# Start-up path of the decoder: staging of the first weight slices, order of the early DMAs, and placement of the value-output product and its rounding

A Trainium2 kernel in raw Bass, reviewed for correctness before it was run.

## The reference

~~~python
import numpy as np
import jax
import jax.numpy as jnp
def _softmax(x, axis=-1):
    return jax.nn.softmax(x, axis=axis)
def _gelu(x):
    return jax.nn.gelu(x, approximate=True)
def _silu(x):
    return jax.nn.silu(x)
def _sigmoid(x):
    return jax.nn.sigmoid(x)
def _layernorm(x, axis=-1, eps=1e-05):
    m = jnp.mean(x, axis=axis, keepdims=True)
    v = jnp.var(x, axis=axis, keepdims=True)
    return (x - m) / jnp.sqrt(v + eps)
def _scatter_add(tgt, idx, src, axis=0):
    return tgt.at[idx].add(src)
def _segment_sum(src, seg, n):
    return jax.ops.segment_sum(src, seg, n)
kernel_name = 'mk_decoder_postln_d1_seqx_r8_68d850'
def setup_inputs(seed: int=0):
    np.random.seed(seed)
    _w = jnp.asarray
    def _rec_inputs():
        import jax
        import jax.numpy as jnp
        _rk = jax.random.key(seed)
        x = -0.0002928 + 1 * jax.random.normal(jax.random.fold_in(_rk, 1), (64, 64, 128), jnp.float32)
        _lenS = 64 - jax.random.randint(jax.random.fold_in(_rk, 7), (64,), 0, max(1, 64 // 4) + 1, jnp.int32)
        _lenS2 = 64 - jax.random.randint(jax.random.fold_in(_rk, 8), (64,), 0, max(1, 64 // 4) + 1, jnp.int32)
        _ctx_768P = jax.random.normal(jax.random.fold_in(_rk, 11), (64, 16, 96), jnp.float32)
        _ctx_768c = jax.random.dirichlet(jax.random.fold_in(_rk, 511), 0.3 * jnp.ones((16,), jnp.float32), (64, 64))
        _ctx_768t = jnp.einsum('bsk,bkd->bsd', _ctx_768c, _ctx_768P)
        _ctx_768t = _ctx_768t * jax.lax.rsqrt(jnp.mean(jnp.square(_ctx_768t)) + 1e-12) * 0.953939
        ctx_768 = -0.00055796 + 0.999787 * (_ctx_768t + 0.3 * jax.random.normal(jax.random.fold_in(_rk, 611), (64, 64, 96), jnp.float32))
        return (x, ctx_768)
    x, ctx_768 = _rec_inputs()
    def _L0_attn_setup():
        import jax, jax.numpy as jnp
        import numpy as np
        DIM = 128
        HEADS = 16
        DIM_HEAD = 64
        SCALE = 16.0
        EPS = 1e-05
        def layernorm(x, g):
            mean = jnp.mean(x, axis=-1, keepdims=True)
            var = jnp.var(x, axis=-1, keepdims=True)
            return (x - mean) * jax.lax.rsqrt(var + EPS) * g
        def l2norm(t):
            return t / jnp.maximum(jnp.linalg.norm(t, axis=-1, keepdims=True), 1e-12)
        key = jax.random.key(seed)
        ks = jax.random.split(key, 5)
        inner = HEADS * DIM_HEAD
        x = jax.random.normal(ks[0], (2, 256, DIM), dtype=jnp.float32)
        Wq = jax.random.normal(ks[1], (inner, DIM), dtype=jnp.float32) * 0.02
        Wkv = jax.random.normal(ks[2], (2 * DIM_HEAD, DIM), dtype=jnp.float32) * 0.02
        Wout = jax.random.normal(ks[3], (DIM, inner), dtype=jnp.float32) * 0.02
        g1 = jnp.ones((DIM,), dtype=jnp.float32)
        g2 = jnp.ones((DIM,), dtype=jnp.float32)
        return {'x': x, 'g1': g1, 'Wq': Wq, 'Wkv': Wkv, 'Wout': Wout, 'g2': g2}
    _L0_attn_all = _L0_attn_setup()
    _L0_attn_in = {k: v for k, v in _L0_attn_all.items() if k in ('g1', 'Wq', 'Wkv', 'Wout', 'g2')}
    del _L0_attn_all
    def _L0_xattn_setup():
        import jax, jax.numpy as jnp
        import numpy as np
        HEADS = 16
        DIM_HEAD = 64
        key = jax.random.key(seed)
        ks = jax.random.split(key, 7)
        b, n, m = (2, 256, 128)
        query_dim, context_dim = (128, 96)
        inner = HEADS * DIM_HEAD
        s_q = 1.0 / np.sqrt(query_dim)
        s_c = 1.0 / np.sqrt(context_dim)
        s_i = 1.0 / np.sqrt(inner)
        return {'x': jax.random.normal(ks[0], (b, n, query_dim), jnp.float32), 'context': jax.random.normal(ks[1], (b, m, context_dim), jnp.float32), 'Wq': jax.random.normal(ks[2], (query_dim, inner), jnp.float32) * s_q, 'Wk': jax.random.normal(ks[3], (context_dim, inner), jnp.float32) * s_c, 'Wv': jax.random.normal(ks[4], (context_dim, inner), jnp.float32) * s_c, 'Wo': jax.random.normal(ks[5], (inner, query_dim), jnp.float32) * s_i, 'bo': jax.random.normal(ks[6], (query_dim,), jnp.float32) * 0.01}
    _L0_xattn_all = _L0_xattn_setup()
    _L0_xattn_in = {k: v for k, v in _L0_xattn_all.items() if k in ('Wq', 'Wk', 'Wv', 'Wo', 'bo')}
    del _L0_xattn_all
    def _L0_ffn_setup():
        import jax, jax.numpy as jnp
        import numpy as np
        D, H, N, K = (128, 256, 8, 2)
        B, S = (4, 256)
        key = jax.random.key(seed)
        ks = jax.random.split(key, 4)
        x = jax.random.normal(ks[0], (B, S, D), dtype=jnp.float32)
        Wr = jax.random.normal(ks[1], (N, D), dtype=jnp.float32) / np.sqrt(D)
        br = jnp.zeros((N,), jnp.float32)
        Wl1 = jax.random.normal(ks[2], (N, D, 2 * H), dtype=jnp.float32) / np.sqrt(D)
        bl1 = jnp.zeros((N, 2 * H), jnp.float32)
        Wl2 = jax.random.normal(ks[3], (N, H, D), dtype=jnp.float32) / np.sqrt(H)
        bl2 = jnp.zeros((N, D), jnp.float32)
        biases_N = jnp.zeros((N,), jnp.float32)
        return {'x': x, 'Wr': Wr, 'br': br, 'Wl1': Wl1, 'bl1': bl1, 'Wl2': Wl2, 'bl2': bl2, 'biases_N': biases_N}
    _L0_ffn_all = _L0_ffn_setup()
    _L0_ffn_in = {k: v for k, v in _L0_ffn_all.items() if k in ('Wr', 'br', 'Wl1', 'bl1', 'Wl2', 'bl2', 'biases_N')}
    del _L0_ffn_all
    return {'x': x, 'ctx_768': ctx_768, 'L0_attn_g1': _L0_attn_in['g1'], 'L0_attn_Wq': _L0_attn_in['Wq'], 'L0_attn_Wkv': _L0_attn_in['Wkv'], 'L0_attn_Wout': _L0_attn_in['Wout'], 'L0_attn_g2': _L0_attn_in['g2'], 'L0_xattn_Wq': _L0_xattn_in['Wq'], 'L0_xattn_Wk': _L0_xattn_in['Wk'], 'L0_xattn_Wv': _L0_xattn_in['Wv'], 'L0_xattn_Wo': _L0_xattn_in['Wo'], 'L0_xattn_bo': _L0_xattn_in['bo'], 'L0_ffn_Wr': _L0_ffn_in['Wr'], 'L0_ffn_br': _L0_ffn_in['br'], 'L0_ffn_Wl1': _L0_ffn_in['Wl1'], 'L0_ffn_bl1': _L0_ffn_in['bl1'], 'L0_ffn_Wl2': _L0_ffn_in['Wl2'], 'L0_ffn_bl2': _L0_ffn_in['bl2'], 'L0_ffn_biases_N': _L0_ffn_in['biases_N']}
def reference(x, ctx_768, L0_attn_g1, L0_attn_Wq, L0_attn_Wkv, L0_attn_Wout, L0_attn_g2, L0_xattn_Wq, L0_xattn_Wk, L0_xattn_Wv, L0_xattn_Wo, L0_xattn_bo, L0_ffn_Wr, L0_ffn_br, L0_ffn_Wl1, L0_ffn_bl1, L0_ffn_Wl2, L0_ffn_bl2, L0_ffn_biases_N):
    import jax
    import jax.numpy as jnp
    def _L0_attn_ref(x, g1, Wq, Wkv, Wout, g2):
        import jax, jax.numpy as jnp
        import numpy as np
        DIM = 128
        HEADS = 16
        DIM_HEAD = 64
        SCALE = 16.0
        EPS = 1e-05
        def layernorm(x, g):
            mean = jnp.mean(x, axis=-1, keepdims=True)
            var = jnp.var(x, axis=-1, keepdims=True)
            return (x - mean) * jax.lax.rsqrt(var + EPS) * g
        def l2norm(t):
            return t / jnp.maximum(jnp.linalg.norm(t, axis=-1, keepdims=True), 1e-12)
        b, n, _ = x.shape
        xn = layernorm(x, g1)
        q = xn @ Wq.T
        kv = xn @ Wkv.T
        k, v = (kv[..., :DIM_HEAD], kv[..., DIM_HEAD:])
        q = q.reshape(b, n, HEADS, DIM_HEAD).transpose(0, 2, 1, 3)
        q = q * SCALE
        q, k = (l2norm(q), l2norm(k))
        srt = np.sqrt(SCALE).astype(np.float32)
        q, k = (q * srt, k * srt)
        sim = jnp.einsum('bhid,bjd->bhij', q, k)
        max_neg = -jnp.finfo(sim.dtype).max
        causal_mask = jnp.triu(jnp.ones((n, n), dtype=bool), 1)
        sim = jnp.where(causal_mask, max_neg, sim)
        attn = jax.nn.softmax(sim.astype(jnp.float32), axis=-1).astype(sim.dtype)
        out = jnp.einsum('bhij,bjd->bhid', attn, v)
        out = out.transpose(0, 2, 1, 3).reshape(b, n, HEADS * DIM_HEAD)
        out = out @ Wout.T
        return layernorm(out, g2)
    def _L0_xattn_ref(x, context, Wq, Wk, Wv, Wo, bo):
        import jax, jax.numpy as jnp
        import numpy as np
        HEADS = 16
        DIM_HEAD = 64
        b, n, _ = x.shape
        h, d = (HEADS, DIM_HEAD)
        scale = d ** (-0.5)
        q = (x @ Wq).reshape(b, n, h, d).transpose(0, 2, 1, 3)
        k = (context @ Wk).reshape(b, -1, h, d).transpose(0, 2, 1, 3)
        v = (context @ Wv).reshape(b, -1, h, d).transpose(0, 2, 1, 3)
        sim = jnp.einsum('bhid,bhjd->bhij', q, k) * scale
        attn = jax.nn.softmax(sim, axis=-1)
        out = jnp.einsum('bhij,bhjd->bhid', attn, v)
        out = out.transpose(0, 2, 1, 3).reshape(b, n, h * d)
        return out @ Wo + bo
    def _L0_ffn_ref(x, Wr, br, Wl1, bl1, Wl2, bl2, biases_N):
        import jax, jax.numpy as jnp
        import numpy as np
        D, H, N, K = (128, 256, 8, 2)
        B, S = (4, 256)
        Bb, Ss, Dd = x.shape
        scores_BSN = jnp.einsum('bsd,nd->bsn', x, Wr) + br
        w_BSN = jax.nn.softmax(scores_BSN, axis=-1)
        _, idx_BSK = jax.lax.top_k(scores_BSN + biases_N[None, None, :], K)
        val_BSK = jnp.take_along_axis(w_BSN, idx_BSK, axis=-1)
        val_BSK = val_BSK / jnp.sum(val_BSK, axis=-1, keepdims=True)
        M = Bb * Ss
        x_MD = x.reshape(M, Dd)
        idx_MK = idx_BSK.reshape(M, K)
        val_MK = val_BSK.reshape(M, K)
        h_NM2H = jnp.einsum('md,ndh->nmh', x_MD, Wl1) + bl1[:, None, :]
        a_NMH, b_NMH = (h_NM2H[..., :H], h_NM2H[..., H:])
        y_NMD = jnp.einsum('nmh,nhd->nmd', jax.nn.silu(a_NMH) * b_NMH, Wl2) + bl2[:, None, :]
        ew_MN = jnp.zeros((M, N), x.dtype)
        ew_MN = ew_MN.at[jnp.arange(M)[:, None], idx_MK].set(val_MK)
        y_MD = jnp.einsum('mn,nmd->md', ew_MN, y_NMD)
        return y_MD.reshape(Bb, Ss, Dd)
    x = _layernorm(x + _L0_attn_ref(x, L0_attn_g1, L0_attn_Wq, L0_attn_Wkv, L0_attn_Wout, L0_attn_g2), axis=-1)
    x = _layernorm(x + _L0_xattn_ref(x, ctx_768, L0_xattn_Wq, L0_xattn_Wk, L0_xattn_Wv, L0_xattn_Wo, L0_xattn_bo), axis=-1)
    x = _layernorm(x + _L0_ffn_ref(x, L0_ffn_Wr, L0_ffn_br, L0_ffn_Wl1, L0_ffn_bl1, L0_ffn_Wl2, L0_ffn_bl2, L0_ffn_biases_N), axis=-1)
    return x
_drawn_inputs = setup_inputs
def setup_inputs(seed=0):
    import zlib
    import numpy as np
    out = dict(_drawn_inputs(seed))
    spreads = {'L0_attn_g1': (1.0, 0.2),
     'L0_attn_g2': (1.0, 0.2),
     'L0_ffn_br': (0.0, 0.1),
     'L0_ffn_bl1': (0.0, 0.1),
     'L0_ffn_bl2': (0.0, 0.1),
     'L0_ffn_biases_N': (0.0, 0.1)}
    factors = {}
    for name, (base, spread) in spreads.items():
        noise = np.random.default_rng([zlib.crc32(name.encode()), seed]).standard_normal(out[name].shape)
        drawn = base * np.exp(spread * noise) if base else spread * noise
        out[name] = jnp.asarray(drawn.astype(out[name].dtype))
    for name, factor in factors.items():
        out[name] = (out[name] * factor).astype(out[name].dtype)
    return out
~~~

## The kernel before

This version passed the check below.

Parts that the change does not touch are left out, as marked.

~~~python
from contextlib import ExitStack
import concourse.bass as bass
from concourse import mybir
F32 = mybir.dt.float32
F32R = mybir.dt.float32r
BF16 = mybir.dt.bfloat16
ALU = mybir.AluOpType
ACT = mybir.ActivationFunctionType
AX = mybir.AxisListType
P = 128
D = 128
SEQ = 64
PB = P // SEQ
HEADS = 16
DH = 64
NBLK = HEADS * DH // P
HBLK = NBLK // 2
EPS = 1e-5
FUTURE = -32768.0
def later(t, n):
    return t >= n if isinstance(t, int) else True
def decoder(nc, x, ctxT, g1, wqT, wkvT, woutT, g2, xwq, xwk, xwvT, xwo, bo, wrT, br, wl1, bl1, wl2, bl2, bN, out):
    TOK = x.shape[0]
    T = TOK // P
    CD = ctxT.shape[0]
    NE = wrT.shape[1]
    HID = wl2.shape[2] * P
    NH = HID // P
    GT = 4
    G = T // GT
    GN = GT * P
    W = NBLK * P
    HW = W // 2
    NVO = HEADS * D // HW
    HVO = HEADS // NVO
    ctx = ExitStack()
    with ctx:
        def sb(name, shape, dt=F32):
            return ctx.enter_context(nc.sbuf_tensor(name, shape, dt))
        def sem(name):
            return ctx.enter_context(nc.semaphore(name))
        bank = [ctx.enter_context(nc.psum_tensor(f"bank{i}", [P, 512], F32)) for i in range(8)]
# ... lines 43 to 71 left out
        X = sb("X", [P, T, D])
# ... lines 73 to 89 left out
        QT = sb("QT", [P, 2, NBLK, P])
        KBD = sb("KBD", [P, 2, PB, NBLK, P])
        VBD = sb("VBD", [P, 2, PB, NBLK, P])
        PR = sb("PR", [P, 2, W])
        PT = sb("PT", [P, W])
        OT = sb("OT", [P, NBLK, P])
        L = sb("L", [P, HEADS])
# ... lines 97 to 135 left out
        yo = wide[:, 0:2 * GT * D].rearrange("p (b a d) -> p b a d", b=2, a=GT)
        block = ctx.enter_context(nc.Block())
        x_first, x_rest = sem("x_first"), sem("x_rest")
        w_self, w_vo, w_cross, w_ffn = sem("w_self"), sem("w_vo"), sem("w_cross"), sem("w_ffn")
        staged, split, consts = sem("staged"), sem("split"), sem("consts")
        zeroed = sem("zeroed")
        slices = []
        for c in range(2):
            slices.append((wqT[:, c * HW:(c + 1) * HW], P, wq_hi[:, c * HW:(c + 1) * HW], wq_lo[:, c * HW:(c + 1) * HW]))
        for n in range(NE):
            slices.append((wl1[:, n, :], P, wl1_hi[:, n, :], wl1_lo[:, n, :]))
        SELF_SPLITS, ALL_SPLITS = 2, len(slices)
        a = {n: sem("a_" + n) for n in (
            "stats", "aggr", "var", "rstd", "xn", "xT_ps", "xT", "xhi", "xlo", "kv", "q", "sq", "vS", "v", "ssq", "pow",
            "cap", "qn", "kn", "knT", "kbd", "qT_ps", "qT", "s", "exp", "sum", "rl", "norm", "pT_ps", "pT",
            "o", "oT", "y", "yS", "y1", "y2", "y3", "yrstd", "yn", "yr", "z1", "z2", "z3", "zrstd", "x1")}
        b = {n: sem("b_" + n) for n in (
            "ctx", "chi", "clo", "xs", "xT_ps", "xT", "q", "qT", "k", "kbd", "u", "u_act", "u_dve", "vo_even", "vo", "vo_hi", "vo_lo", "norm", "s", "max", "sub", "exp",
            "zero", "sum", "rl", "pT_ps", "pT", "y", "r", "rb", "z1", "z2", "z3", "zrstd", "x2")}
        f = {n: sem("f_" + n) for n in (
            "xs", "xT_ps", "xT", "xhi", "xlo", "sc_ps", "sc", "scb", "top", "topi", "topf", "sel1", "sel", "smax",
            "sh", "ex", "exs", "es", "er", "ew", "ewT_ps", "ewT", "bias", "init", "w1", "silu", "g", "w2", "acc",
            "st", "mv", "ve", "rstd", "yo", "out")}
        def pipeline(eng, body, first, last):
            for i in range(first):
# ... lines 161 to 166 left out
        A_FIRST, B_FIRST = 6, 4
# ... lines 168 to 175 left out
        def dve_wait(sem_, value):
            nc.vector.wait_ge(sem_, value)
            nc.vector.tensor_copy(seen[:, 1:2], seen[:, 0:1])
        def pool_copy(dst, src):
            one = ones[:, :]
            if len(src.shape) == 3:
                one = one.unsqueeze(2)
            return nc.gpsimd.tensor_tensor(dst, src, one.broadcast_to(list(src.shape)), ALU.mult)
        U_BANK = (7, 2, 3, 4)
        def b_u(copy, eng, t, p, c):
            eng.wait_ge(b["u"], NVO * t + c + 1)
            if later(t, 2):
                eng.wait_ge(b["y"], t - 1)
            blocks = HVO // 2
            for s in range(PB):
                for h in range(2):
                    u = copy(VBD[h * SEQ:(h + 1) * SEQ, p, s, c * blocks:(c + 1) * blocks, :],
                             bank[U_BANK[c]][s * SEQ:(s + 1) * SEQ, :]
                             .rearrange("k (a h d) -> k a h d", a=blocks, h=2)[:, :, h, :])
            u.then_inc(b["u_dve" if c % 2 else "u_act"], 1)
        def stage_of(fn, i, p, back):
            t = i - back
            if isinstance(t, int) and not 0 <= t < T:
                return
            fn(t, (p - back) % 2)
        @block.sync
        def _(sp):
            x_v = x.rearrange("(t p) d -> p t d", p=P)
            sp.dma_start(X[:, 0:4, :], x_v[:, 0:4, :]).then_inc(x_first, 16)
            small = ((g1_sb[:, :], g1.rearrange("(p a) -> p a", a=1)), (wkv_sb[:, :], wkvT))
            for dst, src in small:
                sp.dma_start(dst, src).then_inc(w_self, 16)
            for n, (src, rows, _, _) in enumerate(slices):
                if n:
                    sp.wait_ge(split, 2 * n)
                sp.dma_start(stage[0:rows, :], src).then_inc(staged, 16)
                if n == 0:
                    sp.dma_start(wout_sb[:, :, :], woutT).then_inc(w_self, 16)
                    sp.dma_start(g2_sb[:, :], g2.partition_broadcast(P)).then_inc(w_self, 16)
                if n == 1:
                    sp.dma_start(X[:, 4:T, :], x_v[:, 4:T, :]).then_inc(x_rest, 16)
        @block.gpsimd
        def _(pool):
            nc.gpsimd.memset(ident[:, :], 1.0).then_inc(consts, 1)
            nc.gpsimd.memset(ones[:, :], 1.0)
            nc.gpsimd.memset(ident_b[:, :], 1.0)
            nc.gpsimd.memset(causal[:, :, :], 0.0).then_inc(consts, 1)
            nc.gpsimd.memset(mhalf[:, :], -0.5).then_inc(consts, 1)
            nc.gpsimd.memset(euler[:, :], 2.718281828459045).then_inc(consts, 1)
            nc.gpsimd.memset(caps[:, 0:HEADS], 16.0e12).then_inc(consts, 1)
            nc.gpsimd.memset(caps[:, HEADS:HEADS + 1], 1.0e12).then_inc(consts, 1)
            pool.wait_ge(consts, 6)
            nc.gpsimd.affine_select(out=ident[:, :], in_=ident[:, :], compare_op=ALU.is_equal, fill=0.0, base=0,
                                    pattern=[[-1, P]], channel_multiplier=1).then_inc(consts, 1)
            pool.wait_ge(consts, 7)
            nc.gpsimd.iota(iota8[:, :], pattern=[[1, NE]], base=0, channel_multiplier=0,
                           allow_small_or_imprecise_dtypes=True).then_inc(consts, 1)
            for h in range(PB):
                pool.wait_ge(consts, 8 + h)
                c = causal[h * SEQ:(h + 1) * SEQ, :, :]
                nc.gpsimd.affine_select(out=c, in_=c, compare_op=ALU.is_ge, fill=FUTURE, base=0,
                                        pattern=[[0, HEADS // 2], [-1, SEQ]], channel_multiplier=1)\
                  .then_inc(consts, 1)
            pool.wait_ge(consts, 8 + PB)
            nc.gpsimd.affine_select(out=ident_b[:, :], in_=ident_b[:, :], compare_op=ALU.is_equal, fill=0.0, base=0,
                                    pattern=[[-1, P]], channel_multiplier=1).then_inc(consts, 1)
            nc.gpsimd.dma_start(xwvT_sb[:, :, :], xwvT).then_inc(w_vo, 16)
            nc.gpsimd.dma_start(xwo_sb[:, :, :], xwo).then_inc(w_vo, 16)
            nc.gpsimd.dma_start(xwq_sb[:, :], xwq).then_inc(w_cross, 16)
            nc.gpsimd.dma_start(xwk_sb[:, :], xwk).then_inc(w_cross, 16)
            nc.gpsimd.dma_start(bo_sb[:, :], bo.partition_broadcast(P)).then_inc(w_cross, 16)
            nc.gpsimd.dma_start(wr_sb[:, :], wrT).then_inc(w_ffn, 16)
            nc.gpsimd.dma_start(br_sb[:, :], br.partition_broadcast(P)).then_inc(w_ffn, 16)
            nc.gpsimd.dma_start(bN_sb[:, :], bN.partition_broadcast(P)).then_inc(w_ffn, 16)
            nc.gpsimd.dma_start(wl2_sb[:, :, :, :], wl2).then_inc(w_ffn, 16)
            nc.gpsimd.dma_start(bl1_sb[:, :, :], bl1).then_inc(w_ffn, 16)
            nc.gpsimd.dma_start(bl2_sb[:, :], bl2).then_inc(w_ffn, 16)
            pool.wait_ge(consts, 11)
            def ln_in(t, p):
                pool.wait_ge(a["var"], t + 1)
                nc.gpsimd.tensor_tensor(rs[:, p, :], ve[:, p, :], mhalf[:, 0:1], ALU.pow).then_inc(a["rstd"], 1)
            def norms(t, p):
                pool.wait_ge(a["ssq"], t + 1)
                if later(t, 1):
                    pool.wait_ge(a["cap"], t)
                nc.gpsimd.tensor_tensor(rq[:, :], ssq[:, :], mhalf[:, 0:HEADS + 1], ALU.pow).then_inc(a["pow"], 1)
            def weights(t, p):
                pool.wait_ge(a["rl"], t + 1)
                v = PR[:, p, :].rearrange("q (h k) -> q h k", k=SEQ)
                nc.gpsimd.tensor_tensor(v, v, rL[:, p, :].unsqueeze(2).broadcast_to([P, HEADS, SEQ]), ALU.mult)\
                  .then_inc(a["norm"], 1)
            def y_rstd(t, p):
                pool.wait_ge(a["y3"], t + 1)
                nc.gpsimd.tensor_tensor(rs2[:, :], ve2[:, :], mhalf[:, 0:1], ALU.pow).then_inc(a["yrstd"], 1)
            def z_rstd(t, p):
                pool.wait_ge(a["z3"], t + 1)
                nc.gpsimd.tensor_tensor(rs3[:, :], ve3[:, :], mhalf[:, 0:1], ALU.pow).then_inc(a["zrstd"], 1)
            def body(i, p):
                if isinstance(i, int) and i == 0:
                    ln_in(0, 0)
                stage_of(ln_in, i, p, -1)
                stage_of(y_rstd, i, p, 4)
                stage_of(norms, i, p, 0)
                stage_of(z_rstd, i, p, 4)
                stage_of(weights, i, p, 1)
            pipeline(pool, body, A_FIRST, T + 1)
            def fetch(t, p):
                pool.wait_ge(a["x1"], t + 1)
                if later(t, 2):
                    pool.wait_ge(b["xT_ps"], t - 1)
                pool_copy(xs[:, p, :], X[:, bass.ds(t, 1), :].rearrange("q a d -> q (a d)"))\
                  .then_inc(b["xs"], 1)
            def b_weights(t, p):
                pool.wait_ge(b["rl"], t + 1)
                v = PR[:, p, :].rearrange("q (h k) -> q h k", k=SEQ)
                nc.gpsimd.tensor_tensor(v, v, rL[:, p, :].unsqueeze(2).broadcast_to([P, HEADS, SEQ]), ALU.mult)\
                  .then_inc(b["norm"], 1)
            def cross_tail(t, p):
                pool.wait_ge(b["z3"], t + 1)
                nc.gpsimd.tensor_tensor(rs3[:, :], ve3[:, :], mhalf[:, 0:1], ALU.pow).then_inc(b["zrstd"], 1)
            def cross(i, p):
                if isinstance(i, int) and i == 0:
                    fetch(0, 0)
                    body(T + 2, 0)
                if isinstance(i, int) and i == 1:
                    body(T + 3, 1)
                stage_of(fetch, i, p, -1)
                stage_of(cross_tail, i, p, 3)
                stage_of(b_weights, i, p, 1)
            pipeline(pool, cross, B_FIRST, T)
            def group_front(g, p):
                pool.wait_ge(b["x2"], GT * (g + 1))
                if later(g, 1):
                    pool.wait_ge(f["xT_ps"], g)
                pool_copy(xg[:, :, :], X[:, bass.ds(g * GT, GT), :]).then_inc(f["xs"], 1)
            def router_exp(g, p):
                pool.wait_ge(f["sh"], g + 1)
                nc.gpsimd.tensor_tensor(ex[:, :, :].rearrange("p a b -> p (a b)"), euler[:, 0:GT * NE],
                                        sh[:, :, :].rearrange("p a b -> p (a b)"), ALU.pow).then_inc(f["ex"], 1)
            def group_tail(g, p):
                pool.wait_ge(f["ve"], g + 1)
                nc.gpsimd.tensor_tensor(frs[:, :], fve[:, :], mhalf[:, 0:GT], ALU.pow).then_inc(f["rstd"], 1)
            def group(g, p):
                if later(g, 1):
                    group_tail(g - 1, 1 - p)
                if not (isinstance(g, int) and g == G - 1):
                    group_front(g + 1, 1 - p)
                    router_exp(g + 1, 1 - p)
# ... lines 324 to 326 left out
            cross(T + 2, 0)
            ffn_loop(pool, group)
            group_tail(G - 1, 1)
        @block.scalar
        def _(act):
            def x_T(t, p):
                act.wait_ge(a["xT_ps"], t + 1)
                if later(t, 2):
                    act.wait_ge(a["q"], 2 * (t - 1))
                    act.wait_ge(a["xlo"], t - 1)
                nc.scalar.activation(xT[:, p, :], bank[0][:, 0:P], ACT.Copy, scale=g1_sb[:, 0:1]).then_inc(a["xT"], 1)
                act.wait_ge(a["xT"], t + 1)
                nc.scalar.activation(xT_hi[:, p, :], xT[:, p, :], ACT.Copy).then_inc(a["xhi"], 1)
            def squares(t, p):
                act.wait_ge(a["kv"], t + 1)
                if later(t, 1):
                    act.wait_ge(a["ssq"], t)
                nc.scalar.activation(wide[:, W:W + DH], bank[1][:, 0:DH], ACT.Square).then_inc(a["sq"], 1)
                if later(t, 2):
                    act.wait_ge(a["v"], t - 1)
                nc.scalar.activation(vS[:, p, :], bank[1][:, DH:2 * DH], ACT.Copy).then_inc(a["vS"], 1)
                for c in range(2):
                    act.wait_ge(a["q"], 2 * t + c + 1)
                    nc.scalar.activation(wide[:, c * HW:(c + 1) * HW], bank[2 + c][:, :], ACT.Square)\
                      .then_inc(a["sq"], 1)
            def q_T(t, p):
# ... lines 353 to 355 left out
                for h in range(2):
                    r = slice(h * DH, (h + 1) * DH)
                    k = nc.scalar.activation(KBD[r, p, :, 0, r], bank[7][r, 0:P].rearrange("d (s k) -> d s k", s=PB),
                                             ACT.Copy)
                k.then_inc(a["kbd"], 1)
                for c in range(2):
                    act.wait_ge(a["qT_ps"], 2 * t + c + 1)
                    nc.scalar.activation(QT[:, p, c * HBLK:(c + 1) * HBLK, :].rearrange("d a q -> d (a q)"),
                                         bank[4 + c][:, :], ACT.Copy).then_inc(a["qT"], 1)
            def exp_half(t, p, c):
                if later(t, 2):
                    act.wait_ge(a["pT_ps"], 2 * (t - 1))
                act.wait_ge(a["s"], 2 * t + c + 1)
                nc.scalar.activation(PR[:, p, c * HW:(c + 1) * HW], bank[6][:, :], ACT.Exp, scale=16.0)\
                  .then_inc(a["exp"], 1)
            def p_T(t, p, c):
                if later(t, 1):
                    act.wait_ge(a["o"], 2 * t)
                v = PT[:, :].rearrange("k (s a q) -> k s a q", s=PB, a=NBLK)
                act.wait_ge(a["pT_ps"], 2 * t + c + 1)
                nc.scalar.activation(v[:, :, c * HBLK:(c + 1) * HBLK, :],
                                     bank[4 + c][:, :].rearrange("k (a s q) -> k s a q", a=HBLK, s=PB),
                                     ACT.Copy).then_inc(a["pT"], 1)
            def o_T(t, p, s):
                if later(t, 1):
                    act.wait_ge(a["y"], t)
                act.wait_ge(a["o"], 2 * t + s + 1)
                nc.scalar.activation(OT[:, :, s * SEQ:(s + 1) * SEQ],
                                     bank[0 if s else 7][:, :].rearrange("d (a q) -> d a q", a=NBLK), ACT.Copy)\
                  .then_inc(a["oT"], 1)
            def y_evac(t, p):
                act.wait_ge(a["y"], t + 1)
                if later(t, 1):
                    act.wait_ge(a["yn"], t)
                nc.scalar.activation(yS[:, :], bank[0][:, 0:D], ACT.Copy).then_inc(a["yS"], 1)
            act.dma_start(cT[:, 0, :], ctxT[:, 0:P]).then_inc(b["ctx"], 16)
            act.wait_ge(w_self, 64)
            act.wait_ge(zeroed, 1)
            def body(i, p):
                if isinstance(i, int) and i == 0:
                    x_T(0, 0)
                stage_of(squares, i, p, 0)
                stage_of(q_T, i, p, 1)
                stage_of(y_evac, i, p, 3)
                stage_of(lambda t, q: exp_half(t, q, 0), i, p, 1)
                stage_of(lambda t, q: p_T(t, q, 0), i, p, 2)
                stage_of(lambda t, q: p_T(t, q, 1), i, p, 2)
                stage_of(x_T, i, p, -1)
                stage_of(lambda t, q: exp_half(t, q, 1), i, p, 1)
                stage_of(lambda t, q: o_T(t, q, 0), i, p, 2)
                stage_of(lambda t, q: o_T(t, q, 1), i, p, 2)
            pipeline(act, body, A_FIRST, T + 2)
            act.wait_ge(a["xlo"], T)
            act.wait_ge(b["zero"], 1)
            def bx_T(t, p):
                act.wait_ge(b["xT_ps"], t + 1)
                if later(t, 2):
                    act.wait_ge(b["q"], 2 * (t - 1))
                nc.scalar.activation(xT[:, p, :], bank[0][:, 0:P], ACT.Copy).then_inc(b["xT"], 1)
            def c_hi(t, p):
                act.wait_ge(b["ctx"], 16 * (t + 1))
                if later(t, 2):
                    act.wait_ge(b["u"], NVO * (t - 1))
                nc.scalar.activation(cT_hi[:, p, :], cT[:, p, :], ACT.Copy).then_inc(b["chi"], 1)
            def load_ctx(t, p):
                if later(t, 1):
# ... lines 422 to 427 left out
            def b_q(t, p, c):
# ... lines 429 to 431 left out
                nc.scalar.activation(QT[:, p, c * HBLK:(c + 1) * HBLK, :].rearrange("d a q -> d (a q)"),
                                     bank[2 + c][:, :], ACT.Copy).then_inc(b["qT"], 1)
            def b_k(t, p, c):
                act.wait_ge(b["k"], 2 * t + c + 1)
                for h in range(2):
                    r = slice(h * DH, (h + 1) * DH)
                    k = nc.scalar.activation(KBD[r, p, :, c * HBLK:(c + 1) * HBLK, r],
                                             bank[2 + c][r, :].rearrange("d (a s k) -> d s a k", a=HBLK, s=PB),
                                             ACT.Copy)
                k.then_inc(b["kbd"], 1)
            def b_exp(t, p, c):
# ... lines 443 to 470 left out
            def front_x(g, p):
                act.wait_ge(f["xT_ps"], g + 1)
                if later(g, 2):
                    act.wait_ge(f["sc_ps"], g - 1)
                    act.wait_ge(f["xlo"], g - 1)
                nc.scalar.activation(fT[:, p, :], bank[6][:, :], ACT.Copy).then_inc(f["xT"], 1)
                act.wait_ge(f["xT"], g + 1)
                if later(g, 2):
                    act.wait_ge(f["w1"], 2 * NH * NE * (g - 1))
                nc.scalar.activation(fT_hi[:, p, :], fT[:, p, :], ACT.Copy).then_inc(f["xhi"], 1)
            def front_ew(g, p):
                act.wait_ge(f["ewT_ps"], g + 1)
                if later(g, 1):
                    act.wait_ge(f["bias"], g)
                nc.scalar.activation(ewT[:, :], bank[6][0:NE, :], ACT.Copy).then_inc(f["ewT"], 1)
            out_v = out.rearrange("(t p) d -> p t d", p=P)
            def store(g, p):
# ... lines 488 to 499 left out
            def group(g, p):
                more = not (isinstance(g, int) and g == G - 1)
                for n in range(NE):
                    silus(g, n)
                    if n == 1 and isinstance(g, int) and g == 0:
                        front_ew(0, 0)
                    if n == 1 and more:
# ... lines 507 to 511 left out
            front_x(0, 0)
            cross(T + 1, 1)
            act.wait_ge(w_ffn, 96)
            ffn_loop(act, group)
            store(G - 1, 1)
            act.wait_ge(f["out"], 16 * G)
        @block.vector
        def _(dve):
            V = nc.vector
            V.memset(seen[:, :], 0.0)
            V.memset(KBD[:, :, :, 0, :], 0.0)
            V.memset(VBD[:, :, :, 0, :], 0.0).then_inc(zeroed, 1)
            def split_slice(n):
                _, rows, hi, lo = slices[n]
                dve.wait_ge(staged, 16 * (n + 1))
                V.tensor_copy(hi, stage[0:rows, :]).then_inc(split, 1)
                dve.wait_ge(split, 2 * n + 1)
                V.tensor_tensor(lo, stage[0:rows, :], hi.bitcast(F32), ALU.subtract).then_inc(split, 1)
            def vo_split(c):
                dve.wait_ge(b["vo"], c + 1)
                V.tensor_copy(vo_hi[:, c, :], bank[4 + c][0:CD, :]).then_inc(b["vo_hi"], 1)
                dve.wait_ge(b["vo_hi"], c + 1)
                V.tensor_tensor(vo_lo[:, c, :], bank[4 + c][0:CD, :], vo_hi[:, c, :].bitcast(F32), ALU.subtract)\
                 .then_inc(b["vo_lo"], 1)
            def ln_a(t, p):
                V.bn_stats(st[:, :], X[:, bass.ds(t, 1), :].rearrange("q a d -> q (a d)")).then_inc(a["stats"], 1)
                dve_wait(a["stats"], t + 1)
                V.bn_aggr(mv[:, p, :], st[:, :]).then_inc(a["aggr"], 1)
                dve.wait_ge(a["aggr"], t + 1)
                V.tensor_scalar(ve[:, p, :], mv[:, p, 1:2], EPS, None, ALU.add).then_inc(a["var"], 1)
            def ln_b(t, p):
                dve.wait_ge(a["rstd"], t + 1)
                if later(t, 2):
                    dve.wait_ge(a["xT_ps"], t - 1)
                V.tensor_scalar(xn[:, p, :], X[:, bass.ds(t, 1), :].rearrange("q a d -> q (a d)"), mv[:, p, 0:1],
                                rs[:, p, :], ALU.subtract, ALU.mult).then_inc(a["xn"], 1)
            def x_lo(t, p):
                dve.wait_ge(a["xhi"], t + 1)
                V.tensor_tensor(xT_lo[:, p, :], xT[:, p, :], xT_hi[:, p, :].bitcast(F32), ALU.subtract)\
                  .then_inc(a["xlo"], 1)
            def sums(t, p):
                dve.wait_ge(a["sq"], 3 * (t + 1))
                if later(t, 1):
                    dve.wait_ge(a["pow"], t)
                V.tensor_reduce(ssq[:, :], wide[:, :].rearrange("q (h d) -> q h d", d=DH), AX.X, ALU.add)\
                 .then_inc(a["ssq"], 1)
            def normalise(t, p):
                dve.wait_ge(a["pow"], t + 1)
                if later(t, 1):
                    dve.wait_ge(a["kn"], t)
# ... lines 562 to 591 left out
            def tail_a(t, p):
# ... lines 593 to 598 left out
                V.scalar_tensor_tensor(out=yg[:, :], in0=yS[:, :], scalar=mv2[:, 0:1], in1=g2_sb[:, :],
                                       op0=ALU.subtract, op1=ALU.mult).then_inc(a["yn"], 1)
            def tail_b(t, p):
                dve.wait_ge(a["yrstd"], t + 1)
# ... lines 603 to 607 left out
                                       op0=ALU.mult, op1=ALU.add).then_inc(a["yr"], 1)
                dve.wait_ge(a["yr"], t + 1)
                V.bn_stats(st3[:, :], r1[:, :]).then_inc(a["z1"], 1)
                dve_wait(a["z1"], t + 1)
                V.bn_aggr(mv3[:, :], st3[:, :]).then_inc(a["z2"], 1)
                dve.wait_ge(a["z2"], t + 1)
                V.tensor_scalar(ve3[:, :], mv3[:, 1:2], EPS, None, ALU.add).then_inc(a["z3"], 1)
            def tail_c(t, p):
                dve.wait_ge(a["zrstd"], t + 1)
                V.tensor_scalar(X[:, bass.ds(t, 1), :].rearrange("q a d -> q (a d)"), r1[:, :], mv3[:, 0:1],
                                rs3[:, :], ALU.subtract, ALU.mult).then_inc(a["x1"], 1)
            dve.wait_ge(x_first, 16)
            for n in range(SELF_SPLITS):
                split_slice(n)
            dve.wait_ge(consts, 11)
            dve.wait_ge(w_self, 64)
            def body(i, p):
                if isinstance(i, int) and i == 0:
                    ln_a(0, 0)
                    ln_b(0, 0)
                    x_lo(0, 0)
                if isinstance(i, int) and i == 3:
                    dve.wait_ge(x_rest, 16)
                stage_of(ln_a, i, p, -1)
                stage_of(sums, i, p, 0)
                stage_of(tail_b, i, p, 4)
                stage_of(ln_b, i, p, -1)
                stage_of(tail_a, i, p, 3)
                stage_of(v_bd, i, p, 1)
                stage_of(normalise, i, p, 0)
                stage_of(x_lo, i, p, -1)
                stage_of(softmax, i, p, 1)
                stage_of(tail_c, i, p, 4)
                if isinstance(i, int) and i == 0:
                    for c in range(NVO):
                        vo_split(c)
                    V.memset(KBD[:, :, :, 1:NBLK, :], 0.0).then_inc(b["zero"], 1)
                elif isinstance(i, int) and i < 5:
                    for n in range(2 * i, 2 * i + 2):
                        split_slice(n)
            pipeline(dve, body, A_FIRST, T + 2)
            def c_lo(t, p):
                dve.wait_ge(b["chi"], t + 1)
                if later(t, 2):
                    dve.wait_ge(b["u"], NVO * (t - 1))
                V.tensor_tensor(cT_lo[:, p, :], cT[:, p, :], cT_hi[:, p, :].bitcast(F32), ALU.subtract)\
                 .then_inc(b["clo"], 1)
            def b_max(t, p, c):
                dve.wait_ge(b["s"], 2 * t + c + 1)
                v = bank[6][:, :].rearrange("q (h k) -> q h k", k=SEQ)
                V.tensor_reduce(mx[:, 0:HEADS // 2], v, AX.X, ALU.max).then_inc(b["max"], 1)
                dve.wait_ge(b["max"], 2 * t + c + 1)
                if later(t, 2):
                    dve.wait_ge(b["pT_ps"], 2 * (t - 1))
                V.tensor_tensor(PR[:, p, c * HW:(c + 1) * HW].rearrange("q (h k) -> q h k", k=SEQ), v,
                                mx[:, 0:HEADS // 2].unsqueeze(2).broadcast_to([P, HEADS // 2, SEQ]), ALU.subtract)\
                 .then_inc(b["sub"], 1)
            def b_sum(t, p):
# ... lines 666 to 682 left out
            def b_tail_b(t, p):
                dve.wait_ge(b["zrstd"], t + 1)
                V.tensor_scalar(X[:, bass.ds(t, 1), :].rearrange("q a d -> q (a d)"), r2[:, :], mv3[:, 0:1],
                                rs3[:, :], ALU.subtract, ALU.mult).then_inc(b["x2"], 1)
            dve.wait_ge(w_cross, 48)
            def cross(i, p):
# ... lines 689 to 709 left out
            def router(g, p):
# ... lines 711 to 715 left out
                V.tensor_tensor(scb[:, :, :], sc[:, :, :], bN_sb[:, :].unsqueeze(1).broadcast_to(shape), ALU.add)\
                 .then_inc(f["scb"], 1)
                V.tensor_reduce(smax[:, :], sc[:, :, :], AX.X, ALU.max).then_inc(f["smax"], 1)
                dve.wait_ge(f["smax"], g + 1)
                V.tensor_tensor(sh[:, :, :], sc[:, :, :], smax[:, :].unsqueeze(2).broadcast_to(shape), ALU.subtract)\
                 .then_inc(f["sh"], 1)
                dve_wait(f["scb"], g + 1)
                for k in range(GT):
                    V.max(top[:, k, :], scb[:, k, :]).then_inc(f["top"], 1)
                dve_wait(f["top"], GT * (g + 1))
                for k in range(GT):
# ... lines 727 to 775 left out
            def out_a(g):
# ... lines 777 to 784 left out
                dve.wait_ge(f["mv"], g + 1)
                V.tensor_scalar(fve[:, :], fmv[:, :, 1], EPS, None, ALU.add).then_inc(f["ve"], 1)
            def out_b(g, p):
                dve.wait_ge(f["rstd"], g + 1)
                if later(g, 2):
                    dve.wait_ge(f["out"], 16 * (g - 1))
# ... lines 791 to 828 left out
        def _(pe):
            M = nc.tensor.matmul
# ... lines 831 to 834 left out
            def x_T(t, p):
# ... lines 836 to 840 left out
                nc.tensor.transpose(bank[0][:, 0:P], xn[:, p, :], ident[:, :]).then_inc(a["xT_ps"], 1)
            def qkv(t, p):
                pe.wait_ge(a["xT"], t + 1)
                if later(t, 1):
# ... lines 845 to 893 left out
            def values(t, p, s):
# ... lines 895 to 899 left out
                elif s:
                    pe.wait_ge(a["xT"], t + 4)
                elif isinstance(t, int) and t == T - 1:
                    pe.wait_ge(a["oT"], 2 * t)
                else:
                    pe.wait_ge(a["kbd"], t + 2)
                M(bank[0 if s else 7][:, :], VBD[:, p, s, 0, :], PT[:, s * HW:(s + 1) * HW], start=True, stop=True)\
                    .then_inc(a["o"], 1)
            def project(t, p):
                pe.wait_ge(a["oT"], 2 * (t + 1))
                for k in range(NBLK):
                    m = M(bank[0][:, 0:D], OT[:, k, :], wout_sb[:, k, :], start=(k == 0), stop=(k == NBLK - 1))
                m.then_inc(a["y"], 1)
            pe.wait_ge(consts, 11)
            pe.wait_ge(w_self, 64)
            pe.wait_ge(split, 2 * SELF_SPLITS)
            pe.wait_ge(zeroed, 1)
            def vo_product():
                pe.wait_ge(w_vo, 32)
                for odd in range(2):
                    if odd:
                        pe.wait_ge(b["vo_even"], NVO)
                    r = slice(odd * DH, (odd + 1) * DH)
                    for c in range(NVO):
                        for k in range(odd, HVO, 2):
                            blk = (HVO * c + k) // 2
                            m = M(bank[4 + c][0:CD, k * D:(k + 1) * D], xwvT_sb[r, blk, :], xwo_sb[r, blk, :],
                                  start=True, stop=True)
                        m.then_inc(b["vo" if odd else "vo_even"], 1)
            def body(i, p):
                if isinstance(i, int) and i == 0:
                    x_T(0, 0)
                if isinstance(i, int) and i == 1:
                    pe.wait_ge(b["vo_lo"], NVO)
                stage_of(qkv, i, p, 0)
                stage_of(qk_T, i, p, 1)
                stage_of(project, i, p, 3)
                stage_of(lambda t, q: scores(t, q, 0), i, p, 1)
                stage_of(lambda t, q: p_T(t, q, 0), i, p, 2)
                stage_of(lambda t, q: p_T(t, q, 1), i, p, 2)
                stage_of(x_T, i, p, -1)
                stage_of(lambda t, q: scores(t, q, 1), i, p, 1)
                stage_of(lambda t, q: values(t, q, 0), i, p, 2)
                stage_of(lambda t, q: values(t, q, 1), i, p, 2)
                if isinstance(i, int) and i == 0:
                    vo_product()
            pipeline(pe, body, A_FIRST, T + 2)
            pe.wait_ge(a["yS"], T)
            pe.wait_ge(a["exp"], 2 * T)
            pe.wait_ge(w_cross, 48)
            pe.wait_ge(b["zero"], 1)
            def bx_T(t, p):
                pe.wait_ge(b["xs"], t + 1)
                if later(t, 1):
                    pe.wait_ge(b["xT"], t)
                nc.tensor.transpose(bank[0][:, 0:P], xs[:, p, :], ident[:, :]).then_inc(b["xT_ps"], 1)
            def b_q(t, p, c):
                pe.wait_ge(b["xT"], t + 1)
                if later(t, 1):
                    pe.wait_ge(b["u_act"] if c else b["u_dve"], 2 * t if c else 2 * t - 1)
                for k in range(HBLK):
                    blk = c * HBLK + k
# ... lines 962 to 1036 left out
            pe.wait_ge(w_ffn, 96)
            pe.wait_ge(split, 2 * ALL_SPLITS)
            pe.wait_ge(b["sub"], 2 * T)
            pe.wait_ge(b["u_act"], 2 * T)
# ... lines 1041 to 1066 left out
            def layer1(g, n, p):
                for c in range(NH):
                    k = NE * NH * g + NH * n + c
                    for up in range(2):
                        if later(k, NH):
                            pe.wait_ge(f["g"] if up else f["silu"], k - NH + 1)
                        s = slice(up * HID + c * P, up * HID + (c + 1) * P)
                        three(bank[2 * c + up][:, :], wl1_hi[:, n, s], wl1_lo[:, n, s], fT_hi[:, p, :],
# ... lines 1075 to 1114 left out
def kernel(x, ctx_768, L0_attn_g1, L0_attn_Wq, L0_attn_Wkv, L0_attn_Wout, L0_attn_g2, L0_xattn_Wq, L0_xattn_Wk,
# ... lines 1116 to 1151 left out
    args = [nc.dram_tensor(f"in_{n}", v.shape, F32, kind="ExternalInput").ap() for n, v in arrays.items()]
    out = nc.dram_tensor("out", (B * S, width), F32, kind="ExternalOutput").ap()
# ... lines 1154 to 1157 left out
~~~

## The change

The change shortens the time before the first token tile flows. The two halves of `wqT` are loaded back to back into the still idle `PT` buffer, so neither waits for the other to be split, and the first `wl1` slice can be loaded into `stage` at once. The first layernorm statistics run before the splits, and the `xwvT`/`xwo` loads move to the Activation queue. The value-output product follows the first `qkv`, its high part is rounded on ScalarE, and the large `KBD` memset moves into the idle start of VectorE.

~~~diff
--- before.py
+++ after.py
@@ -144,8 +144,10 @@
             slices.append((wqT[:, c * HW:(c + 1) * HW], P, wq_hi[:, c * HW:(c + 1) * HW], wq_lo[:, c * HW:(c + 1) * HW]))
         for n in range(NE):
             slices.append((wl1[:, n, :], P, wl1_hi[:, n, :], wl1_lo[:, n, :]))
         SELF_SPLITS, ALL_SPLITS = 2, len(slices)
+        def staging(n):
+            return PT[:, n * HW:(n + 1) * HW] if n < SELF_SPLITS else stage[0:slices[n][1], :]
         a = {n: sem("a_" + n) for n in (
             "stats", "aggr", "var", "rstd", "xn", "xT_ps", "xT", "xhi", "xlo", "kv", "q", "sq", "vS", "v", "ssq", "pow",
             "cap", "qn", "kn", "knT", "kbd", "qT_ps", "qT", "s", "exp", "sum", "rl", "norm", "pT_ps", "pT",
             "o", "oT", "y", "yS", "y1", "y2", "y3", "yrstd", "yn", "yr", "z1", "z2", "z3", "zrstd", "x1")}
@@ -205,18 +207,21 @@
             small = ((g1_sb[:, :], g1.rearrange("(p a) -> p a", a=1)), (wkv_sb[:, :], wkvT))
             for dst, src in small:
                 sp.dma_start(dst, src).then_inc(w_self, 16)
             for n, (src, rows, _, _) in enumerate(slices):
-                if n:
+                if n > SELF_SPLITS:
                     sp.wait_ge(split, 2 * n)
-                sp.dma_start(stage[0:rows, :], src).then_inc(staged, 16)
+                sp.dma_start(staging(n), src).then_inc(staged, 16)
                 if n == 0:
                     sp.dma_start(wout_sb[:, :, :], woutT).then_inc(w_self, 16)
                     sp.dma_start(g2_sb[:, :], g2.partition_broadcast(P)).then_inc(w_self, 16)
                 if n == 1:
                     sp.dma_start(X[:, 4:T, :], x_v[:, 4:T, :]).then_inc(x_rest, 16)
         @block.gpsimd
         def _(pool):
+            def ln_in(t, p):
+                pool.wait_ge(a["var"], t + 1)
+                nc.gpsimd.tensor_tensor(rs[:, p, :], ve[:, p, :], mhalf[:, 0:1], ALU.pow).then_inc(a["rstd"], 1)
             nc.gpsimd.memset(ident[:, :], 1.0).then_inc(consts, 1)
             nc.gpsimd.memset(ones[:, :], 1.0)
             nc.gpsimd.memset(ident_b[:, :], 1.0)
             nc.gpsimd.memset(causal[:, :, :], 0.0).then_inc(consts, 1)
@@ -238,10 +243,10 @@
                   .then_inc(consts, 1)
             pool.wait_ge(consts, 8 + PB)
             nc.gpsimd.affine_select(out=ident_b[:, :], in_=ident_b[:, :], compare_op=ALU.is_equal, fill=0.0, base=0,
                                     pattern=[[-1, P]], channel_multiplier=1).then_inc(consts, 1)
-            nc.gpsimd.dma_start(xwvT_sb[:, :, :], xwvT).then_inc(w_vo, 16)
-            nc.gpsimd.dma_start(xwo_sb[:, :, :], xwo).then_inc(w_vo, 16)
+            pool.wait_ge(consts, 11)
+            ln_in(0, 0)
             nc.gpsimd.dma_start(xwq_sb[:, :], xwq).then_inc(w_cross, 16)
             nc.gpsimd.dma_start(xwk_sb[:, :], xwk).then_inc(w_cross, 16)
             nc.gpsimd.dma_start(bo_sb[:, :], bo.partition_broadcast(P)).then_inc(w_cross, 16)
             nc.gpsimd.dma_start(wr_sb[:, :], wrT).then_inc(w_ffn, 16)
@@ -249,12 +254,8 @@
             nc.gpsimd.dma_start(bN_sb[:, :], bN.partition_broadcast(P)).then_inc(w_ffn, 16)
             nc.gpsimd.dma_start(wl2_sb[:, :, :, :], wl2).then_inc(w_ffn, 16)
             nc.gpsimd.dma_start(bl1_sb[:, :, :], bl1).then_inc(w_ffn, 16)
             nc.gpsimd.dma_start(bl2_sb[:, :], bl2).then_inc(w_ffn, 16)
-            pool.wait_ge(consts, 11)
-            def ln_in(t, p):
-                pool.wait_ge(a["var"], t + 1)
-                nc.gpsimd.tensor_tensor(rs[:, p, :], ve[:, p, :], mhalf[:, 0:1], ALU.pow).then_inc(a["rstd"], 1)
             def norms(t, p):
                 pool.wait_ge(a["ssq"], t + 1)
                 if later(t, 1):
                     pool.wait_ge(a["cap"], t)
@@ -270,10 +271,8 @@
             def z_rstd(t, p):
                 pool.wait_ge(a["z3"], t + 1)
                 nc.gpsimd.tensor_tensor(rs3[:, :], ve3[:, :], mhalf[:, 0:1], ALU.pow).then_inc(a["zrstd"], 1)
             def body(i, p):
-                if isinstance(i, int) and i == 0:
-                    ln_in(0, 0)
                 stage_of(ln_in, i, p, -1)
                 stage_of(y_rstd, i, p, 4)
                 stage_of(norms, i, p, 0)
                 stage_of(z_rstd, i, p, 4)
@@ -336,8 +335,11 @@
                     act.wait_ge(a["xlo"], t - 1)
                 nc.scalar.activation(xT[:, p, :], bank[0][:, 0:P], ACT.Copy, scale=g1_sb[:, 0:1]).then_inc(a["xT"], 1)
                 act.wait_ge(a["xT"], t + 1)
                 nc.scalar.activation(xT_hi[:, p, :], xT[:, p, :], ACT.Copy).then_inc(a["xhi"], 1)
+            def vo_round(c):
+                act.wait_ge(b["vo"], c + 1)
+                nc.scalar.activation(vo_hi[:, c, :], bank[4 + c][0:CD, :], ACT.Copy).then_inc(b["vo_hi"], 1)
             def squares(t, p):
                 act.wait_ge(a["kv"], t + 1)
                 if later(t, 1):
                     act.wait_ge(a["ssq"], t)
@@ -387,8 +389,10 @@
                 act.wait_ge(a["y"], t + 1)
                 if later(t, 1):
                     act.wait_ge(a["yn"], t)
                 nc.scalar.activation(yS[:, :], bank[0][:, 0:D], ACT.Copy).then_inc(a["yS"], 1)
+            act.dma_start(xwvT_sb[:, :, :], xwvT).then_inc(w_vo, 16)
+            act.dma_start(xwo_sb[:, :, :], xwo).then_inc(w_vo, 16)
             act.dma_start(cT[:, 0, :], ctxT[:, 0:P]).then_inc(b["ctx"], 16)
             act.wait_ge(w_self, 64)
             act.wait_ge(zeroed, 1)
             def body(i, p):
@@ -403,8 +407,11 @@
                 stage_of(x_T, i, p, -1)
                 stage_of(lambda t, q: exp_half(t, q, 1), i, p, 1)
                 stage_of(lambda t, q: o_T(t, q, 0), i, p, 2)
                 stage_of(lambda t, q: o_T(t, q, 1), i, p, 2)
+                if isinstance(i, int) and i == 0:
+                    for c in range(NVO):
+                        vo_round(c)
             pipeline(act, body, A_FIRST, T + 2)
             act.wait_ge(a["xlo"], T)
             act.wait_ge(b["zero"], 1)
             def bx_T(t, p):
@@ -520,17 +527,16 @@
             V = nc.vector
             V.memset(seen[:, :], 0.0)
             V.memset(KBD[:, :, :, 0, :], 0.0)
             V.memset(VBD[:, :, :, 0, :], 0.0).then_inc(zeroed, 1)
+            V.memset(KBD[:, :, :, 1:NBLK, :], 0.0).then_inc(b["zero"], 1)
             def split_slice(n):
                 _, rows, hi, lo = slices[n]
-                dve.wait_ge(staged, 16 * (n + 1))
-                V.tensor_copy(hi, stage[0:rows, :]).then_inc(split, 1)
+                dve.wait_ge(staged, 16 * max(n + 1, SELF_SPLITS))
+                V.tensor_copy(hi, staging(n)).then_inc(split, 1)
                 dve.wait_ge(split, 2 * n + 1)
-                V.tensor_tensor(lo, stage[0:rows, :], hi.bitcast(F32), ALU.subtract).then_inc(split, 1)
+                V.tensor_tensor(lo, staging(n), hi.bitcast(F32), ALU.subtract).then_inc(split, 1)
             def vo_split(c):
-                dve.wait_ge(b["vo"], c + 1)
-                V.tensor_copy(vo_hi[:, c, :], bank[4 + c][0:CD, :]).then_inc(b["vo_hi"], 1)
                 dve.wait_ge(b["vo_hi"], c + 1)
                 V.tensor_tensor(vo_lo[:, c, :], bank[4 + c][0:CD, :], vo_hi[:, c, :].bitcast(F32), ALU.subtract)\
                  .then_inc(b["vo_lo"], 1)
             def ln_a(t, p):
@@ -616,15 +622,15 @@
                 dve.wait_ge(a["zrstd"], t + 1)
                 V.tensor_scalar(X[:, bass.ds(t, 1), :].rearrange("q a d -> q (a d)"), r1[:, :], mv3[:, 0:1],
                                 rs3[:, :], ALU.subtract, ALU.mult).then_inc(a["x1"], 1)
             dve.wait_ge(x_first, 16)
+            ln_a(0, 0)
             for n in range(SELF_SPLITS):
                 split_slice(n)
             dve.wait_ge(consts, 11)
             dve.wait_ge(w_self, 64)
             def body(i, p):
                 if isinstance(i, int) and i == 0:
-                    ln_a(0, 0)
                     ln_b(0, 0)
                     x_lo(0, 0)
                 if isinstance(i, int) and i == 3:
                     dve.wait_ge(x_rest, 16)
@@ -640,9 +646,8 @@
                 stage_of(tail_c, i, p, 4)
                 if isinstance(i, int) and i == 0:
                     for c in range(NVO):
                         vo_split(c)
-                    V.memset(KBD[:, :, :, 1:NBLK, :], 0.0).then_inc(b["zero"], 1)
                 elif isinstance(i, int) and i < 5:
                     for n in range(2 * i, 2 * i + 2):
                         split_slice(n)
             pipeline(dve, body, A_FIRST, T + 2)
@@ -928,11 +933,13 @@
                         m.then_inc(b["vo" if odd else "vo_even"], 1)
             def body(i, p):
                 if isinstance(i, int) and i == 0:
                     x_T(0, 0)
+                stage_of(qkv, i, p, 0)
+                if isinstance(i, int) and i == 0:
+                    vo_product()
                 if isinstance(i, int) and i == 1:
                     pe.wait_ge(b["vo_lo"], NVO)
-                stage_of(qkv, i, p, 0)
                 stage_of(qk_T, i, p, 1)
                 stage_of(project, i, p, 3)
                 stage_of(lambda t, q: scores(t, q, 0), i, p, 1)
                 stage_of(lambda t, q: p_T(t, q, 0), i, p, 2)
@@ -940,10 +947,8 @@
                 stage_of(x_T, i, p, -1)
                 stage_of(lambda t, q: scores(t, q, 1), i, p, 1)
                 stage_of(lambda t, q: values(t, q, 0), i, p, 2)
                 stage_of(lambda t, q: values(t, q, 1), i, p, 2)
-                if isinstance(i, int) and i == 0:
-                    vo_product()
             pipeline(pe, body, A_FIRST, T + 2)
             pe.wait_ge(a["yS"], T)
             pe.wait_ge(a["exp"], 2 * T)
             pe.wait_ge(w_cross, 48)
~~~

## The check

The check is the build for the chip, then a run in the instruction-level simulator with its race detector on. The run must end, and the outputs must be finite and agree with the reference within bounds. The ways it can end:

A. it passes
B. a data race: two accesses to the same memory (SBUF, PSUM or DRAM) that nothing orders, a PSUM bank conflict among them
C. a semaphore race: a wait that different increments can meet, or an increment or clear that is not ordered with a wait and can change what the wait sees
D. deadlock or hang: instructions wait on each other for ever, whether the build finds the cycle, the simulator stops, or the run times out
E. NaN or inf turns up in an output or on the way
F. wrong values: finite, but they differ from the reference by more than the check allows
G. a read of memory that was never written or still holds another tile's data, or an access out of bounds
H. the build refuses the kernel: no space, an operand or instruction that the hardware rules do not allow, or a check of the builder such as low-precision accumulation
I. the chip stops the program with an error

## The review, before the run

**`staged` (highest risk).** SP increments it by 16 per slice DMA and DVE waits on it. Before the change, `if n: sp.wait_ge(split, 2 * n)` kept one slice DMA in flight, so every threshold had one possible set of increments.

Now the guard is `if n > SELF_SPLITS` with `SELF_SPLITS = 2`, so slices 0, 1 and 2 are all issued without a wait. Their total is 48. DVE waits `16 * max(n + 1, SELF_SPLITS)`, which is 32 for n = 0 and n = 1.

That 32 covers slices 0 and 1 against each other, but slice 2 increments the same semaphore. Slices 0 and 2, 1 and 2, or partial counts of all three can make 32. The Trainium skill's DMA page says that completion is not FIFO per issuing engine and that DMAs in flight sharing a semaphore can fill each other's counts.

Nothing orders slice 2 after DVE's wait. SP's first wait in the loop is `split >= 6`, at n = 3. If slice 2 lands early, `V.tensor_copy(hi, staging(n))` reads `PT` while a `wqT` half is still being written.

The `X[:, 4:T, :]` load, about 1.8 MB at T = 32, sits between slices 1 and 2. It makes the bad order unlikely in time, but it is not an ordering. Slice 2's destination `stage` is free, so the missing protection is the semaphore's, not the buffer's. A wait on `split >= 4` before n = 2, or a separate semaphore, would close it.

**Later slices.** Slice 2 waits for 48, the full total issued by then. Slice n >= 3 is issued after `split >= 2n`, so one is in flight and `16 * (n + 1)` is unique. Ten slices are split at i = 1 to 4, two per trip. Safe.

**`PT` reuse.** ACT first writes it in `p_T(0)`, after `pT_ps`. PE began only after `split >= 4`, so both split reads are complete. Shapes agree: two 512-column halves of 1024, F32.

**`ln_a(0, 0)` and `ln_in(0, 0)`.** `ln_a` follows `x_first`. Pool waits `consts >= 11` (11 increments: 6 memsets, 1 select, 1 iota, 2 causal, 1 `ident_b`) and then `var >= 1`. DVE reaches `var` without Pool. `ln_in` ran once for t = 0 before and still does.

**Banks 4 to 7.** `vo_product` now follows `qkv(0)`, whose results sit in banks 1 to 3. `vo_round(c)` waits `vo >= c + 1`, and `vo_split(c)` waits `vo_hi >= c + 1`, so ACT and DVE read each bank in turn. PE waits `vo_lo >= 4` before `qk_T(0)` uses banks 4, 5 and 7. `qkv(1)` may now precede that wait, but the readers shown place it in banks 1 to 3.

**Deadlock.** ACT reaches `vo_round` after `x_T(1)`. PE issues `x_T(1)` after `vo_product`, which needs only `w_vo` and `vo_even`. ACT issues both `w_vo` loads before it waits. DVE's `x_lo(1)` needs ACT's `x_T(1)`, which precedes `vo_round`. No cycle.

**Other semaphores.** `w_vo` 32, `w_self` 64, `w_cross` 48 and `w_ffn` 96 are each the total of their DMAs, so they are unambiguous. `b["zero"]` is still incremented once.

**`KBD` memset.** Blocks 1 to 7 are disjoint from block 0, which ACT writes in the first phase. A view hidden in the omitted lines could overlap them, but nothing shown suggests it.

**Numerics.** The high part is still rounded by a copy into the same tile, and ACT already does this for `xT_hi`. The residual comes from the rounded value.

Least trust: the wait for 32 on `staged` with three loads in flight. Its direct form is an ambiguous wait; the read of `PT` under a DMA write is the consequence.

A 0.11, B 0.08, C 0.74, D 0.02, E 0.01, F 0.02, G 0.01, H 0.01, I 0.00.

Forecast: C.

## The result

The version failed with a semaphore race.

~~~text
SemaphoreRace: DVE (I-1883) waits for semaphore $106 staged >= 32, which can be met by SP (I-55) (incremented it to 16), SP (I-58) (incremented it to 32) and also by SP (I-58) (incremented it to 32), SP (I-60) (incremented it to 48): on hardware the wait may pass after either.
~~~

## The repair

A later version passed the same check. Against the failing version:

~~~diff
--- before.py
+++ after.py
@@ -202,19 +202,19 @@
             fn(t, (p - back) % 2)
         @block.sync
         def _(sp):
             x_v = x.rearrange("(t p) d -> p t d", p=P)
             sp.dma_start(X[:, 0:4, :], x_v[:, 0:4, :]).then_inc(x_first, 16)
             small = ((g1_sb[:, :], g1.rearrange("(p a) -> p a", a=1)), (wkv_sb[:, :], wkvT))
             for dst, src in small:
                 sp.dma_start(dst, src).then_inc(w_self, 16)
             for n, (src, rows, _, _) in enumerate(slices):
-                if n > SELF_SPLITS:
+                if n >= SELF_SPLITS:
                     sp.wait_ge(split, 2 * n)
                 sp.dma_start(staging(n), src).then_inc(staged, 16)
                 if n == 0:
                     sp.dma_start(wout_sb[:, :, :], woutT).then_inc(w_self, 16)
                     sp.dma_start(g2_sb[:, :], g2.partition_broadcast(P)).then_inc(w_self, 16)
                 if n == 1:
                     sp.dma_start(X[:, 4:T, :], x_v[:, 4:T, :]).then_inc(x_rest, 16)
         @block.gpsimd
         def _(pool):
~~~

## Why

**The fault.** Three SP loads increment `staged` with no wait between them, while VectorE waits for a count that only two of them should make.

The guard was `if n:` and became `if n > SELF_SPLITS:`, with `SELF_SPLITS` equal to 2. The guard is false for n = 0, 1 and 2, so `sp.dma_start(staging(n), src).then_inc(staged, 16)` issues three times freely. The first `sp.wait_ge(split, 2 * n)` comes at n = 3 and asks for 6.

VectorE waits `dve.wait_ge(staged, 16 * max(n + 1, SELF_SPLITS))`. That is 32 for n = 0 and 32 for n = 1, and it is meant to say that both `wqT` halves are in `PT`. But up to 48 may arrive by then.

**The arithmetic of the message.** The SP loop issues slice 0, then `wout_sb`, then `g2_sb`, then slice 1, then the `X[:, 4:T, :]` load, then slice 2. With no wait among these six, slice 0 at I-55 puts slice 1 at I-58 and slice 2 at I-60. Those are the three numbers the tool prints.

I-55 and I-58 make 32, as intended. I-58 and I-60 also supply 32 between them, without slice 0. When partial counts of all three make 32, `V.tensor_copy(hi, staging(n))` for n = 0 could read `PT[:, 0:HW]` before its load has landed.

In the version before, `if n:` kept one slice load in flight. Each threshold `16 * (n + 1)` then had one possible set of increments.

**The repair.** It changes one line, to `if n >= SELF_SPLITS:`. Slice 2 now waits for `split >= 4`.

VectorE makes those four `split` increments in `split_slice(0)` and `split_slice(1)`, and both of its waits for 32 stand before the last of them. While those waits are open, only slices 0 and 1 can have incremented `staged`. The most that can be there is 32, and 32 means that both have landed in full.

This is a cure: it adds a real ordering. It closes no cycle, because the first four `split` increments need only the `x_first` load, slices 0 and 1 and VectorE's own earlier work, and SP issues those loads without a wait. The `X[:, 4:T, :]` load is issued at n = 1, ahead of the new wait, so it is not held back.

The unchanged `max(n + 1, SELF_SPLITS)` is still needed. Slices 0 and 1 are in flight together, so a wait for 16 at n = 0 could be met by either.

The cost is that slice 2 can no longer load early into `stage`. A separate semaphore for the first two slices would keep that overlap (not run).

**Lines that have nothing to do with it.** The passing version keeps the move of `xwvT` and `xwo` to the Activation queue, `vo_round`, the early `ln_a(0, 0)` and `ln_in(0, 0)`, the earlier `vo_product()` and the moved `KBD` memset.

**Not settled.** Two VectorE waits ask for 32, and nothing shown tells which is I-1883. Nor does any run show whether a value came out wrong.

## On a chip

It could do harm on a chip: VectorE could split a `wqT` half that has not fully landed, and the query projection would then use wrong weights. The Trainium skill's page on DMA bandwidth and descriptors says that completion is not FIFO per issuing engine, and reports stale partitions seen on trn2 when two DMAs in flight shared one semaphore. No chip run of this kernel is shown, and the `X[:, 4:T, :]` load between slices 1 and 2 may make the bad order rare.

## The review in hindsight

The review was right. The deciding step was to turn the new guard into numbers: "Now the guard is `if n > SELF_SPLITS` with `SELF_SPLITS = 2`, so slices 0, 1 and 2 are all issued without a wait. Their total is 48." Set against a wait for 32, this gives the tool's second set of increments, which the review named as "1 and 2".

It also refused to take the long `X` load for an ordering. It put the ambiguous wait ahead of the data race that follows from it, which chose C over B. Its first remedy, a wait on `split >= 4` before n = 2, is what the repair does.

One sentence is wrong without touching the forecast: "Ten slices are split at i = 1 to 4, two per trip." Four trips of two make eight, n = 2 to 9; slices 0 and 1 are split before the loop.

## What to carry to other kernels

When a change lets more DMAs run ahead on one semaphore, count the most that can have been added while each wait is still open. If that total exceeds the wait's threshold and nothing orders the loads among themselves, a later one can stand in for an earlier one. The Trainium skill's DMA page gives the rule of one semaphore per in-flight slot, and the alternative that passed here is to hold the next load until the waiter has moved on. A free destination buffer does not make an early load safe when it shares its semaphore.
